# A change to a kernel

A Trainium2 kernel in raw Bass. Each change is traced through the code before it is run; then its result is given, and at the end why.

## The inputs

From the reference program:

~~~python
kernel_name = 'mk_macaron_d1_jaxref_r8_90a7e0'
_drawn_inputs = setup_inputs
def setup_inputs(seed: int=0):
    np.random.seed(seed)
    _w = jnp.asarray
    def _L0_attn_setup():
        import jax, jax.numpy as jnp
        import numpy as np
        N_HEAD = 16
        EPS = 1e-05
        ROPE_BASE = 10000.0
        key = jax.random.key(seed)
        ks = jax.random.split(key, 6)
        B, T, C = (2, 256, 128)
        s = 0.02
        return {'x': jax.random.normal(ks[0], (B, T, C), dtype=jnp.float32), 'wq': jax.random.normal(ks[1], (C, C), dtype=jnp.float32) * s, 'wk': jax.random.normal(ks[2], (C, C), dtype=jnp.float32) * s, 'wv': jax.random.normal(ks[3], (C, C), dtype=jnp.float32) * s, 'wproj': jax.random.normal(ks[4], (C, C), dtype=jnp.float32) * s, 'g_rms': jnp.ones((C // N_HEAD,), dtype=jnp.float32)}
    _L0_attn_in = _L0_attn_setup()
    def _L0_ffn_setup():
        import jax, jax.numpy as jnp
        import numpy as np
        D_MODEL, D_FF, N_EXP = (128, 512, 8)
        key = jax.random.key(seed)
        ks = jax.random.split(key, 8)
        s = lambda fan_in: 1.0 / np.sqrt(fan_in)
        x = jax.random.normal(ks[0], (4, 256, D_MODEL), dtype=jnp.float32)
        Wr = jax.random.uniform(ks[1], (N_EXP, D_MODEL), jnp.float32, -s(D_MODEL), s(D_MODEL))
        br = jax.random.uniform(ks[2], (N_EXP,), jnp.float32, -s(D_MODEL), s(D_MODEL))
        W1 = jax.random.uniform(ks[3], (N_EXP, D_FF, D_MODEL), jnp.float32, -s(D_MODEL), s(D_MODEL))
        b1 = jax.random.uniform(ks[4], (N_EXP, D_FF), jnp.float32, -s(D_MODEL), s(D_MODEL))
        W2 = jax.random.uniform(ks[5], (N_EXP, D_MODEL, D_FF), jnp.float32, -s(D_FF), s(D_FF))
        b2 = jax.random.uniform(ks[6], (N_EXP, D_MODEL), jnp.float32, -s(D_FF), s(D_FF))
        return {'x': x, 'Wr': Wr, 'br': br, 'W1': W1, 'b1': b1, 'W2': W2, 'b2': b2}
    _L0_ffn_in = _L0_ffn_setup()
    _d = {'L0_attn_x': _L0_attn_in['x'], 'L0_attn_wq': _L0_attn_in['wq'], 'L0_attn_wk': _L0_attn_in['wk'], 'L0_attn_wv': _L0_attn_in['wv'], 'L0_attn_wproj': _L0_attn_in['wproj'], 'L0_attn_g_rms': _L0_attn_in['g_rms'], 'L0_ffn_Wr': _L0_ffn_in['Wr'], 'L0_ffn_br': _L0_ffn_in['br'], 'L0_ffn_W1': _L0_ffn_in['W1'], 'L0_ffn_b1': _L0_ffn_in['b1'], 'L0_ffn_W2': _L0_ffn_in['W2'], 'L0_ffn_b2': _L0_ffn_in['b2']}
    _x0 = _d['L0_attn_x']
    _d['L0_attn_x'] = jax.random.normal(jax.random.fold_in(jax.random.key(seed), 1), (16, 256, 128), dtype=_x0.dtype)
    del _x0
    return _d
def setup_inputs(seed=0):
    import zlib
    import numpy as np
    out = dict(_drawn_inputs(seed))
    spreads = {'L0_attn_g_rms': (1.0, 0.6)}
    factors = {'L0_attn_wq': 6.196, 'L0_attn_wk': 8.0, 'L0_attn_wv': 5.443, 'L0_attn_wproj': 5.307}
    for name, (base, spread) in spreads.items():
        noise = np.random.default_rng([zlib.crc32(name.encode()), seed]).standard_normal(out[name].shape)
        drawn = base * np.exp(spread * noise) if base else spread * noise
        out[name] = jnp.asarray(drawn.astype(out[name].dtype))
    for name, factor in factors.items():
        out[name] = (out[name] * factor).astype(out[name].dtype)
    return out
~~~

## The kernel

This version passes the check below. Parts that the changes do not touch are left out, as marked.

~~~python
import concourse.bass as bass
from concourse import mybir
from contextlib import ExitStack
import numpy as np
P = 128
SEQ_TILES = 2
N_SEQ = 16
N_TILES = N_SEQ * SEQ_TILES
T = SEQ_TILES * P
N_HEAD = 16
HD = P // N_HEAD
N_EXP = 8
D_FF = 512
FC = D_FF // P
EPS = 1e-5
S_TILES = N_TILES + N_EXP - 1
N_PAIR = N_TILES // 2
CH = 4
# ... lines 19 to 25 stand in the diff
SPLIT = 3 * HD
R_QK = 8
R_V = 5
MAX_LEAD = 6
QKT_LEAD = 7
FIRST = -20
# ... lines 32 to 53 stand in the diff
CAP = N_TILES * P + P
R_X2 = 15
ROUTE_LOTS = ((0, 18), (18, 26), (26, 32))
POOL_NORM_AT = 41
POOL_LOGITS_AT = 44
NORM_AT = {56: 1}
INVERSE_AT = {43: 0, 57: 1}
LOGITS_AT = {57: 1}
HOT_AT = {46: 0, 57: 1}
PICK_AT = {47: 0, 57: 1}
SEEN_AT = {48: 0, 57: 1}
RANK_AT = {51: 0, 59: 1}
PLACE_AT = {51: 0, 59: 1}
# ... lines 67 to 77 left out
def program(nc, x, wqkvT, wpT, g_rms, wrT, br, w1T, b1, w2T, b2,
# ... lines 79 to 81 left out
    ds = bass.ds
    rows = nc.dram_tensor("rows", [N_TILES * P, ROW_STEP], F32).ap()
    slots = nc.dram_tensor("slots", [N_EXP * CAP + P, ROW], F32).ap()
    mid = nc.dram_tensor("mid", [S_TILES * P, P], F32).ap()
    mid_first = nc.dram_tensor("mid_first", [SINGLE * P, P], F32).ap()
    mid_second = nc.dram_tensor("mid_second", [SECOND * P, P], F32).ap()
    x_tiles = x.rearrange("(j p) d -> p j d", p=P)
    row_tiles = rows.rearrange("(j p) d -> p j d", p=P)
    ctx = ExitStack()
    with ctx:
        def sb(name, shape, dt=F32):
            return ctx.enter_context(nc.sbuf_tensor(name, shape, dt))
        def pb(name, shape=(P, 512), dt=F32):
            return ctx.enter_context(nc.psum_tensor(name, list(shape), dt))
        def sem(name):
            return ctx.enter_context(nc.semaphore(name))
        XX = sb("XX", [P, N_TILES, ROW_STEP])
        X, Rstd, NegMr, Id = XX[:, :, 0:P], XX[:, :, P], XX[:, :, P + 1], XX[:, :, P + 2].bitcast(I32)
        XN = sb("XN", [P, 2 * SEQ_TILES, P])
        Sent = sb("Sent", [P, ROW])
# ... lines 102 to 159 left out
        Place = sb("Place", [P, N_TILES, N_EXP])
        Mod = sb("Mod", [P, N_TILES], I32)
        Div = sb("Div", [P, N_TILES], I32)
        ModF = sb("ModF", [P, N_TILES], BF16)
        DivF = sb("DivF", [P, N_TILES], BF16)
        Col = sb("Col", [P, P, 2], BF16)
        Tile = sb("Tile", [P, S_TILES, 2], BF16)
        FromEnd = sb("FromEnd", [P, N_TILES], BF16)
        Row = sb("Row", [P, 1])
        AtCol = sb("AtCol", [P, N_PAIR, P, 2], BF16)
        AtTile = sb("AtTile", [P, N_PAIR, S_TILES, 2], BF16)
        ExpC2 = AtTile[:].rearrange("p b t i -> p (b t i)")[:, 0:S_TILES * 3 * N_EXP].rearrange("p (t x) -> p t x", x=3 * N_EXP)
        Ids = sb("Ids", [P, N_PAIR, 2, S_TILES, 2], BF16)
# ... lines 173 to 182 stand in the diff
        W1 = sb("W1", [P, N_EXP * D_FF])
        Bs = sb("Bs", [P, 2, FC])
        HsT = sb("HsT", [P, 2, FC, P])
        Ys = sb("Ys", [P, R_YS, P])
        QkRaw = sb("QkRaw", [P, 2, SEQ_TILES, 2 * P + N_EXP])
        Vg = sb("Vg", [P, R_V, SEQ_TILES, N_GRP, GH * 32 + HD + 1])
        Sq = sb("Sq", [P, 2, 2, SEQ_TILES, P])
        LgT = Sq[:].rearrange("p u q t d -> p u (q t d)")
        Ss = sb("Ss", [P, 2, SEQ_TILES * 2 * N_HEAD])
        Rr = sb("Rr", [P, 2, SEQ_TILES * 2 * N_HEAD])
        Rot = sb("Rot", [P, 2, 2, SEQ_TILES, P])
        RotB = sb("RotB", [P, 2, SEQ_TILES, P])
        Rn = sb("Rn", [P, 2, SEQ_TILES * 2 * N_HEAD, HD])
        Zero = sb("Zero", [P, HD])
        HL = sb("HL", [P, 2, 2, SEQ_TILES, N_HEAD, 4, HD], F32R)
        QkT = sb("QkT", [P, R_QK, 2, T], F32R)
        Smax = sb("Smax", [P, 2, SEQ_TILES, P])
        NmaxT = sb("NmaxT", [P, 2, T], F32R)
        YuT = sb("YuT", [P, N_GRP, T])
# ... lines 202 to 206 left out
        x_in = [sem(f"x_in{c}") for c in range(N_CHUNK)]
# ... lines 208 to 214 left out
        lgT_ps = sem("lgT_ps")
# ... lines 216 to 218 left out
        stats_done = sem("stats_done")
        tables_ready = sem("tables_ready")
        ln_var = sem("ln_var")
        ln_log = sem("ln_log")
        ln_rstd = sem("ln_rstd")
        ln_shift = sem("ln_shift")
        wr_sum = sem("wr_sum")
        unit_ready = sem("unit_ready")
        wr_centred = sem("wr_centred")
        wpT_ps = sem("wpT_ps")
        wpT_ready = sem("wpT_ready")
        wpr_ps = sem("wpr_ps")
        wpr_ready = sem("wpr_ready")
# ... lines 232 to 238 stand in the diff
        lot_ready = sem("lot_ready")
        lg_terms = sem("lg_terms")
        lg_ready = sem("lg_ready")
        offs_ready = sem("offs_ready")
        xnT_ps = sem("xnT_ps")
        xnT_ready = sem("xnT_ready")
        logits_ps = sem("logits_ps")
        totals_ready = sem("totals_ready")
        after_ready = sem("after_ready")
        counts_ps = sem("counts_ps")
        slots_ready = sem("slots_ready")
        at_col = sem("at_col")
        at_tile = sem("at_tile")
        ids_ready = sem("ids_ready")
        tok_ps = sem("tok_ps")
        tok_ready = sem("tok_ready")
        rows_out = [sem(f"rows_out{c}") for c in range(N_CHUNK)]
# ... lines 256 to 262 stand in the diff
        bs_ready = sem("bs_ready")
        xb_ready = sem("xb_ready")
        h_ps = sem("h_ps")
        hA_ready = sem("hA_ready")
# ... lines 267 to 272 stand in the diff
        lot_stats = sem("lot_stats")
        lot_terms = sem("lot_terms")
        xn_seq = sem("xn_seq")
        filled6 = sem("filled6")
        emptied6 = sem("emptied6")
        filled7 = sem("filled7")
        emptied7 = sem("emptied7")
        ss_sum = sem("ss_sum")
        ss_ready = sem("ss_ready")
        ln_ready = sem("ln_ready")
        rr_ready = sem("rr_ready")
        rot_terms = sem("rot_terms")
        rot_ready = sem("rot_ready")
# ... lines 286 to 288 left out
        max_in = [sem(f"max_in{u}") for u in range(R_QK)]
# ... lines 290 to 294 left out
        const_done = sem("const_done")
        block = ctx.enter_context(nc.Block())
        N_ALL = N_SEQ * N_GRP
        N_CONST = 16
        END = N_ALL + 5
        LOT = [None, slice(0, 2), slice(2, CH)] + [slice(CH * c, CH * c + CH) for c in range(1, N_CHUNK)]
        LN = [slice(0, N_TILES)] + LOT[1:] + [slice(a, b) for a, b in ROUTE_LOTS]
        STATS_AT = {(-3, 1)[c - 2] if c < 4 else 8 * c - 26: c + 2 for c in range(2, N_CHUNK)}
        ROOT_AT = {(-2, 2)[c - 2] if c < 4 else 8 * c - 23: c + 2 for c in range(2, N_CHUNK)}
# ... lines 304 to 314 left out
        def seq(n, lead):
            b, r = divmod(n + lead, N_GRP)
            return b if r == 0 and 0 <= b < N_SEQ else -1
# ... lines 318 to 321 left out
        use6, use7 = {}, {}
        for n in range(FIRST, END):
            for what, lead in (("yb", -5), ("nmaxT", 2), ("proj", -8)):
                if seq(n, lead) >= 0:
                    use7[what, seq(n, lead)] = len(use7) + 1
            if seq(n, -7) >= 0 or seq(n, 17) >= 0:
                use7["turn", n] = len(use7) + 1
# ... lines 329 to 333 left out
            if group(n + QKT_LEAD):
                use7["qkT", n + QKT_LEAD] = len(use7) + 1
            if n in RANK_AT:
                use6["rank", RANK_AT[n]] = len(use6) + 1
        use7["rank", len(ROUTE_LOTS) - 1] = len(use7) + 1
        rank_sems = {i: (filled6, emptied6, use6["rank", i]) for i in RANK_AT.values()}
        rank_sems[len(ROUTE_LOTS) - 1] = filled7, emptied7, use7["rank", len(ROUTE_LOTS) - 1]
        def rank_bank(i):
            return 6 if i in RANK_AT.values() else 7
        def xt_bank(n):
            return n % 2 if n < SINGLE else 0
        def y_bank(n):
            return 6 + n % 2 if n < SINGLE else 1
        def tile_expert(k, t):
# ... lines 348 to 357 stand in the diff
            return TAIL_TILE <= n < S_TILES
        def count(first, n, u):
            return len([t for t in range(first, n + 1) if t % R_YS == u])
        @block.sync
        def _(sp):
            for dst, src in ((I, ident), (Wr, wrT)):
                sp.dma_start(dst[:], src).then_inc(turn_in, 16)
            for c in range(N_CHUNK):
                a, b = c * CH, (c + 1) * CH
                sp.dma_start(X[:, a:b, :], x_tiles[:, a:b, :]).then_inc(x_in[c], 16)
            for dst, src in ((Ones, ones), (Br, br.partition_broadcast(P)), (Before, before),
                             (Rank, expert_rank), (Start, tile_start.rearrange("a t -> (a t)").partition_broadcast(P))):
                sp.dma_start(dst[:], src).then_inc(route_in, 16)
            sp.dma_start(B1rows[:], b1.rearrange("(r p) -> r p", p=P)).then_inc(b1_in, 16)
            half = N_EXP * D_FF // 2
            sp.dma_start(W1[:, 0:half], w1T[:, 0:half]).then_inc(w1_in, 16)
            sp.wait_ge(const_done, N_CONST)
            sp.wait_ge(ln_shift, 1)
            for c in range(N_CHUNK):
                a, b = c * CH, (c + 1) * CH
                sp.dma_start(row_tiles[:, a:b, :], XX[:, a:b, :]).then_inc(rows_out[c], 16)
            sp.dma_start(B2[:], b2.partition_broadcast(P)).then_inc(b2_in, 16)
# ... lines 380 to 385 stand in the diff
                sp.dma_start(Wqkv[:, 0:2 * P], wqkvT[:, 0:2 * P]).then_inc(rope_in, 16)
                sp.dma_start(Wqkv[:, 2 * P + N_EXP:3 * P + N_EXP], wqkvT[:, 2 * P:3 * P]).then_inc(rope_in, 16)
                for g in range(N_GRP):
                    for h in range(GH):
                        at = 2 * GH * HD * (g // 2) + 2 * HD * h + HD * (g % 2)
                        sp.dma_start(Wp[at:at + HD, 0:P], wpT[HD * (GH * g + h):HD * (GH * g + h + 1), :]).then_inc(wp_in, 16)
# ... lines 392 to 412 stand in the diff
            for t in range(FULL):
                fetch_tile(t)
            sp.wait_ge(sent_ready, 1)
            for e in range(N_EXP):
                first = sp.value_load(SentI[0:1, e:e + 1], min_val=0, max_val=N_EXP * CAP - P)
                sp.dma_start(slots[ds(first, P), :], Sent[:]).then_inc(sent_out, 16)
            sp.wait_ge(offs_ready, 2)
            sp.wait_ge(sent_out, 16 * (N_EXP + 1))
            sp.wait_ge(lot_out[2], 16 * (ROUTE_LOTS[2][1] - ROUTE_LOTS[2][0]))
            for t in range(FULL, S_TILES):
                fetch_tile(t)
            for u in range(R_YS):
                sp.wait_ge(y_out[u], 16 * count(S_TILES, 2 * S_TILES - 1, u))
        @block.gpsimd
        def _(pool):
            nc.gpsimd.iota(Col[:], [[1, P], [0, 2]], channel_multiplier=0, allow_small_or_imprecise_dtypes=True).then_inc(const_done, 1)
            nc.gpsimd.iota(Tile[:], [[1, S_TILES], [0, 2]], channel_multiplier=0, allow_small_or_imprecise_dtypes=True).then_inc(const_done, 1)
# ... lines 430 to 436 stand in the diff
            nc.gpsimd.iota(Region[:], [[CAP, N_EXP]], channel_multiplier=0, allow_small_or_imprecise_dtypes=True).then_inc(const_done, 1)
            nc.gpsimd.iota(Id[:], [[P, N_TILES]], channel_multiplier=1).then_inc(const_done, 1)
            nc.gpsimd.memset(Sent[:], 0.0).then_inc(const_done, 1)
            pool.wait_ge(const_done, 12)
            nc.gpsimd.iota(Sent[:, P + 2:P + 3].bitcast(I32), [[0, 1]], base=N_TILES * P, channel_multiplier=0).then_inc(const_done, 1)
# ... lines 442 to 447 stand in the diff
                u = t % R_XS
                if t >= R_XS:
                    pool.wait_ge(y_ready, t - R_XS + 1)
# ... lines 451 to 460 stand in the diff
                pool.indirect_dma_start(
                    slots, bass.IndirectOffsetOnAxis(ap=SlotI[:, j:j + 1], axis=0),
                    XX[:, j, 0:ROW], None,
                    bounds_check=N_EXP * CAP - 1, oob_is_err=False).then_inc(lot_out[i], 16)
            def scatter(t):
                n = S_TILES + t
                pool.wait_ge(y_ready, n + 1)
                pool.indirect_dma_start(
                    out, bass.IndirectOffsetOnAxis(ap=Xs2[:, t % R_X2, P + 2:P + 3].bitcast(I32), axis=0),
                    Ys[:, n % R_YS, :], None,
                    bounds_check=N_TILES * P - 1, oob_is_err=False).then_inc(y_out[n % R_YS], 16)
            def fetch(j):
                whole, tiles = (mid_first, SINGLE) if j < GROUPS[0] else (mid_second, SECOND) if j < GROUPS[1] else (mid, S_TILES)
                pool.indirect_dma_start(
                    X[:, j, :], None, whole,
                    bass.IndirectOffsetOnAxis(ap=SlotI[:, j:j + 1], axis=0),
                    bounds_check=tiles * P - 1, oob_is_err=False).then_inc(mid_in[lot(j)], 16)
            def lot_layernorm(i):
# ... lines 479 to 483 left out
                else:
                    pool.wait_ge(stats_done, N_CHUNK + r.stop // SEQ_TILES)
# ... lines 486 to 521 left out
            def split(b):
# ... lines 523 to 525 left out
                if b >= 2:
                    pool.wait_ge(filled7, use7["qkT", N_GRP * (b - 2) + N_GRP - 1])
                n = SEQ_TILES * N_HEAD
                if b >= len(HIGH_TILE):
                    for qk, slots in HIGH:
                        hl = HL[:, u, qk].rearrange("p t h s d -> p (t h) s d")
                        last = nc.gpsimd.tensor_tensor(hl[:, :, slots, :],
# ... lines 533 to 541 left out
            def lot_logits():
# ... lines 543 to 546 left out
                pool.wait_ge(emptied7, use7["proj", r.stop // SEQ_TILES - 1])
# ... lines 548 to 551 left out
            def step(n):
                if STATS_AT.get(n - 1, 0) >= POOL_LOTS:
                    lot_layernorm(STATS_AT[n - 1])
                if seq(n, 16) >= 0:
                    rope(seq(n, 16), 0)
                if seq(n, 11) > 0:
                    split(seq(n, 11))
                if seq(n, 14) >= 0:
                    rope(seq(n, 14), 1)
                for j in GATHER_AT.get(n, ()):
                    fetch(j)
                if n == POOL_NORM_AT:
                    lot_layernorm(N_LOT + 1)
                if n == POOL_LOGITS_AT:
                    lot_logits()
                if n == DRAIN_AT:
                    nc.gpsimd.drain()
# ... lines 569 to 589 stand in the diff
                for j in range(*ROUTE_LOTS[i]):
                    place(i, j)
            nc.gpsimd.drain()
            last = list(range(*ROUTE_LOTS[2]))
            for t in range(S_TILES):
                for _ in range(2):
                    if t > LAST["place"] and last:
                        place(2, last.pop(0))
                scatter(t)
        @block.tensor
        def _(pe):
            def turn_chunk(c):
                pe.wait_ge(x_in[c], 16)
# ... lines 603 to 607 left out
            def logits(r):
# ... lines 609 to 612 left out
                last.then_inc(lgT_ps, 1)
# ... lines 614 to 618 left out
            def totals():
                pe.wait_ge(totals_ready, 1)
                pe.wait_ge(after_ready, 1)
                first, second, every = (Seen[:, j - 1, :] for j in GROUPS)
                nc.tensor.matmul(PS[:, 3, 0:2 * N_EXP], Ones[:], Seen[:, GROUPS[0] - 1:GROUPS[1]:GROUPS[1] - GROUPS[0], :], start=True, stop=True)
                nc.tensor.matmul(PS[:, 3, 2 * N_EXP:3 * N_EXP], Ones[:], every, start=True, stop=True)
                nc.tensor.matmul(PS[:, 3, 3 * N_EXP:4 * N_EXP], Before[:], first, start=True, stop=True)
                for at, ahead, own in ((4, first, second), (5, second, every)):
                    nc.tensor.matmul(PS[:, 3, at * N_EXP:(at + 1) * N_EXP], After, ahead, start=True, stop=False)
# ... lines 628 to 648 left out
            def experts(k):
                K0 = k * S_TILES
                def x_transpose(t):
                    n = K0 + t
                    pe.wait_ge(xr_ready, n + 1)
                    if n >= SINGLE:
# ... lines 655 to 671 left out
                def down(t):
# ... lines 673 to 676 left out
                    if n >= SINGLE:
                        pe.wait_ge(y_ready, n)
                    elif n >= 2:
                        pe.wait_ge(y_ready, n - 1)
                    for c in range(FC):
                        last = nc.tensor.matmul(PS[:, y_bank(n), 0:P], HsT[:, n % 2, c, :],
                                                W2[:, ds(e * D_FF + c * P, P)], start=(c == 0), stop=(c == FC - 1))
# ... lines 684 to 686 left out
                for t in range(S_TILES + 1):
# ... lines 688 to 705 left out
                    if not k:
# ... lines 707 to 710 left out
                        for n in RAMP_PE.get(t, ()):
                            step(n)
            def fill_const(count):
                for _ in range(count):
                    nc.tensor.matmul(PS[:, 7, :], Col[:, :, 0], Col[:].rearrange("p c i -> p (c i)").unsqueeze(1).to_broadcast([P, 2, 2 * P]),
                                     start=True, stop=True)
            def project_qkv(b, tt):
                if tt == 0:
                    pe.wait_ge(emptied7, use7["turn", N_GRP * b - 17])
# ... lines 720 to 723 left out
            def qk_transpose(m):
                b, g = divmod(m, N_GRP)
# ... lines 726 to 729 left out
                before7 = [k for k, v in use7.items() if v == use7["qkT", m] - 1]
                if before7 and before7[0][0] != "qkT":
                    pe.wait_ge(emptied7, use7["qkT", m] - 1)
# ... lines 733 to 737 left out
            def max_scores(m, pair):
                if pair == 0:
                    pe.wait_ge(emptied7, use7["qkT", m])
# ... lines 741 to 749 left out
                for tt in range(SEQ_TILES):
                    for h in (2 * pair, 2 * pair + 1):
                        rows = slice(32 * h, 32 * h + SPLIT)
                        last = nc.tensor.matmul(PS[:, max_bank(m, pair) + h % 2, tt * T:(tt + 1) * T],
                                                QkT[rows, m % R_QK, 0, tt * P:(tt + 1) * P],
                                                QkT[rows, m % R_QK, 1, :], start=True, stop=True)
                last.then_inc(smax_ps, 1)
            def max_transpose(b):
                pe.wait_ge(smax_ready, 2 * N_GRP * (b + 1))
                if not group(N_GRP * b - 2 + MAX_LEAD):
                    pe.wait_ge(emptied7, use7["nmaxT", b] - 1)
# ... lines 761 to 763 left out
            def scores(m):
                b, g = divmod(m, N_GRP)
                pe.wait_ge(max_in[m % R_QK], 16 * (m // R_QK + 1))
# ... lines 767 to 769 left out
                for c in range(SEQ_TILES):
                    for h in range(GH):
                        rows = slice(32 * h, 32 * h + SPLIT + 1)
                        last = nc.tensor.matmul(PS[:, score_bank(m, h // 2) + h % 2, c * T:(c + 1) * T],
                                                QkT[rows, m % R_QK, 1, c * P:(c + 1) * P],
                                                QkT[rows, m % R_QK, 0, :], start=True, stop=True)
                last.then_inc(score_ps, 1)
            def values(m):
                b, g = divmod(m, N_GRP)
# ... lines 779 to 783 left out
                for c in range(SEQ_TILES):
                    for h in range(GH):
                        at = (GH * 32 + HD + 1) * g + 32 * h - (HD + 1) * (g % 2)
                        last = nc.tensor.matmul(PS[32 * h:32 * h + 32, 6, 0:T], weights[:, c, at:at + 32], Pt[:, m % 2, h, c, :],
# ... lines 788 to 790 left out
            def y_transpose(b):
                pe.wait_ge(emptied6, use6["yu", 2 * b + 1])
                for tt in range(SEQ_TILES):
                    for p in range(2):
                        at = (2 * tt + p) * P
                        last = nc.tensor.transpose(PS[:, 7, at:at + P], YuT[:, (2 * b + p) % N_GRP, tt * P:(tt + 1) * P], I[:])
                last.then_inc(filled7, 1)
            def turn(n):
# ... lines 799 to 801 left out
                if b >= 0:
                    pe.wait_ge(emptied7, use7["yb", b])
# ... lines 804 to 810 left out
            def project(b):
                pe.wait_ge(emptied7, use7["turn", N_GRP * b + 7])
                for tt in range(SEQ_TILES):
                    last = nc.tensor.matmul(PS[:, 7, tt * (P + N_EXP):(tt + 1) * (P + N_EXP)], YnT[:, tt * P:(tt + 1) * P], Wp[:],
                                            start=True, stop=True)
                last.then_inc(filled7, 1)
            def wp_turn():
                pe.wait_ge(wp_in, 16 * N_HEAD)
                pe.wait_ge(y_ready, SINGLE)
                nc.tensor.transpose(PS[:, 7, 0:P], Wp[:, 0:P], I[:]).then_inc(wpT_ps, 1)
            def wp_router():
                pe.wait_ge(rope_in, 16 * 5)
                pe.wait_ge(wr_centred, 2)
                pe.wait_ge(wpT_ready, 1)
                nc.tensor.matmul(PS[:, 7, P:P + N_EXP], WpT[:], WrC, start=True, stop=True).then_inc(wpr_ps, 1)
            def step(n):
                if group(n):
# ... lines 828 to 833 stand in the diff
                    for key in (("yb", seq(n, -5)), ("nmaxT", seq(n, 2)), ("proj", seq(n, -8)), ("turn", n), ("qkT", n + QKT_LEAD)):
                        if key in use7:
                            pe.wait_ge(emptied7, use7[key] - 1)
                            break
                if seq(n, -5) >= 0:
                    y_transpose(seq(n, -5))
                if seq(n, 2) >= 0:
                    max_transpose(seq(n, 2))
                if seq(n, -8) >= 0:
                    project(seq(n, -8))
                if ("turn", n) in use7:
                    turn(n)
                if group(n - 1):
# ... lines 847 to 857 left out
            pe.wait_ge(const_done, 1)
# ... lines 859 to 867 left out
            logits(0)
            turn_chunk(6)
            turn_chunk(7)
            turn_logits(0)
            logits(1)
            pe.wait_ge(route_in, 16 * 5)
            pe.wait_ge(b1_in, 16)
            nc.tensor.transpose(PS[:, 4, 0:N_EXP * FC], B1rows[:], I[0:N_EXP * FC, 0:N_EXP * FC]).then_inc(b1_ps, 1)
            turn_logits(1)
            fill_const(14)
            totals()
            fill_const(22)
            invert()
# ... lines 881 to 887 stand in the diff
        @block.scalar
        def _(act):
            def copy(dst, src):
                return nc.scalar.activation(dst, src, ACT.Copy)
            def inverse_deviation(i):
                r = LN[i]
                act.wait_ge(ln_var, i + 1)
                nc.scalar.activation(LnVar[:, r], Var[:, r], ACT.Ln).then_inc(ln_log, 1)
                act.wait_ge(ln_log, i + 1)
                nc.scalar.activation(Rstd[:, r], LnVar[:, r], ACT.Exp, scale=-0.5).then_inc(ln_rstd, 1)
                if 1 <= i <= N_LOT:
                    nc.scalar.activation(Std[:, r], LnVar[:, r], ACT.Exp, scale=0.5).then_inc(std_ready, 1)
            def chunk_copy(c):
                act.wait_ge(xnT_ps, c + 1)
                copy(XT[:, c, :], PS[:, TURN_BANKS[c % len(TURN_BANKS)], :]).then_inc(xnT_ready, 1)
            def logits_copy(r):
                act.wait_ge(lgT_ps, r + 1)
                copy(LgT[:, r, :], PS[:, LGT_BANKS[r], :]).then_inc(lgT_ready, 1)
            def ids():
                act.wait_ge(at_tile, 1)
                act.wait_ge(const_done, N_CONST)
                nc.scalar.activation(Ids[:, :, 1, :, :], AtTile[:], ACT.Copy, scale=Row[:, 0:1]).then_inc(ids_ready, 1)
            def experts(k):
# ... lines 911 to 927 left out
                def w_copy(t):
# ... lines 929 to 932 left out
                    copy(Ws[:, n % R_WS, :], W1[:, ds(e * D_FF, D_FF)]).then_inc(ws_ready, 1)
# ... lines 934 to 938 left out
                def run():
                    x_evacuate(0)
                    for t in range(S_TILES):
# ... lines 942 to 954 left out
                            for n in DRAIN_SECOND.get(t, ()):
                                step(n)
                        else:
                            if t == WP_TURN:
                                act.wait_ge(wpT_ps, 1)
                                copy(WpT[:], PS[:, 7, 0:P]).then_inc(wpT_ready, 1)
                            if t in INVERSE_TILE:
                                inverse_deviation(INVERSE_TILE[t])
                            for n in RAMP_ACT.get(t, ()):
                                step(n)
                            if t in HIGH_TILE:
                                high(HIGH_TILE[t])
                return begin, run
# ... lines 968 to 973 stand in the diff
            def yu_copy(j):
                b = j // 2
                act.wait_ge(filled6, use6["yu", j])
                if b >= 2:
                    act.wait_ge(filled7, use7["yb", b - 2])
                copy(YuT[:, j % N_GRP, :], PS[:, 6, 0:T]).then_inc(emptied6, 1)
            def max_copy(b):
                act.wait_ge(filled7, use7["nmaxT", b])
                if b >= 2:
                    act.wait_ge(score_ps, N_GRP * (b - 1))
                nc.scalar.activation(NmaxT[:, b % 2, :], PS[:, 7, 0:T], ACT.Copy, bias=-1.0, scale=-1.0).then_inc(emptied7, 1)
            def turn_copy(n):
                b, c = seq(n, -7), seq(n, 17)
                act.wait_ge(filled7, use7["turn", n])
# ... lines 988 to 993 left out
                last.then_inc(emptied7, 1)
            def qkv_copy(b, tt):
# ... lines 996 to 1005 left out
                copy(Vg[:, b % R_V, tt, :, 0:GH * 32].rearrange("p k (h r) -> p k h r", r=32)[:, :, :, 0:HD],
                     PS[:, 6, 2 * P + N_EXP:3 * P + N_EXP].rearrange("p (k h d) -> p k h d", k=N_GRP, d=HD)).then_inc(emptied6, 1)
            def qkT_copy(m):
                act.wait_ge(filled7, use7["qkT", m])
                if m >= R_QK:
                    act.wait_ge(score_ps, m - R_QK + 1)
                copy(QkT[:, m % R_QK].rearrange("p q t -> p (q t)"), PS[:, 7, :]).then_inc(emptied7, 1)
# ... lines 1013 to 1020 left out
            def high(b):
                u, n = b % 2, SEQ_TILES * N_HEAD
                act.wait_ge(rn_ready, b + 1)
                for qk, slots in HIGH:
                    hl = HL[:, u, qk].rearrange("p t h s d -> p (t h) s d")
                    last = copy(hl[:, :, slots, :], Rn[:, u, n * qk:n * qk + n].unsqueeze(2).to_broadcast([P, n, 2, HD]))
                last.then_inc(hi_ready, 1)
            def step(n):
# ... lines 1029 to 1032 left out
                if ("turn", n) in use7:
# ... lines 1034 to 1054 left out
            for c in range(6, N_CHUNK):
# ... lines 1056 to 1071 left out
        def _(dve):
# ... lines 1073 to 1082 left out
            def moments(i):
# ... lines 1084 to 1086 left out
                else:
                    dve.wait_ge(stats_done, N_CHUNK + (r.stop // SEQ_TILES if i else 0))
# ... lines 1089 to 1153 left out
            def tile_experts(a, b, into):
# ... lines 1155 to 1158 left out
                return ts_(into[:, a:b], ExpF[:, a:b], float(N_EXP - 1), None, ALU.min)
# ... lines 1160 to 1164 left out
            def lot_logits(i):
                r = slice(*ROUTE_LOTS[i])
                row_shift(i + 1)
                dve.wait_ge(emptied7, use7["proj", r.stop // SEQ_TILES - 1])
# ... lines 1169 to 1217 left out
            def route():
# ... lines 1219 to 1252 left out
                dve.wait_ge(const_done, N_CONST)
# ... lines 1254 to 1268 left out
                dve.wait_ge(tok_ps, 1)
                link(nc.vector.tensor_copy(TokLo[:], PS[:, 3, S_TILES:2 * S_TILES]))
                link(nc.vector.scalar_tensor_tensor(out=TokF[:], in0=PS[:, 3, 0:S_TILES], scalar=-float(P), in1=TokLo[:],
                                                    op0=ALU.mult, op1=ALU.add))
                ts_(TokI[:], TokF[:], float(N_TILES * P), None, ALU.add).then_inc(tok_ready, 1)
                link(nc.vector.tensor_reduce(ExpF[:], ExpC2, AX, ALU.add))
                link(nc.vector.tensor_copy(ExpI[:], ExpF[:]))
                ts_(ExpI[:], ExpI[:], N_EXP - 1, None, ALU.bitwise_and).then_inc(slots_ready, 1)
                dve.wait_ge(b1_ready, 1)
                dve.wait_ge(b2_in, 16)
                ts_(B2[:], B2[:], 0.5, None, ALU.mult).then_inc(b2_ready, 1)
                dve.wait_ge(b2_ready, 1)
            def experts(k):
# ... lines 1282 to 1289 stand in the diff
                        ALU.mult, ALU.add).then_inc(xr_ready, 1)
                def load(t):
                    n = K0 + t
                    e = dve.value_load(tile_expert(k, t), min_val=0, max_val=N_EXP - 1)
                    if n >= 2:
                        dve.wait_ge(hA_ready, n - 1)
                        dve.wait_ge(hB_ready, relus(n - 1))
                    nc.vector.tensor_copy(Bs[:, n % 2, :], B1T[:, ds(e * FC, FC)]).then_inc(bs_ready, 1)
                    xs = Xs2[:, t % R_X2, 0:P] if k else Xs[:, t % R_XS, 0:P]
                    tt_(xs, xs, B2[:, ds(e * P, P)], ALU.add).then_inc(xb_ready, 1)
                def relu(t):
                    n = K0 + t
                    dve.wait_ge(h_ps, n + 1)
                    dve.wait_ge(bs_ready, n + 1)
                    if n >= 2:
                        dve.wait_ge(y_ps, n - 1)
                    for c in range(2, FC):
                        last = ts_(HsT[:, n % 2, c, :], PS[:, h_bank(n) + 1, (c - 2) * P:(c - 1) * P],
                                   Bs[:, n % 2, c:c + 1], 0.0, ALU.add, ALU.max)
                    last.then_inc(hB_ready, 1)
                def output(t):
                    n = K0 + t
                    dve.wait_ge(y_ps, n + 1)
# ... lines 1313 to 1319 stand in the diff
                    nc.vector.scalar_tensor_tensor(out=Ys[:, n % R_YS, :], in0=PS[:, y_bank(n), 0:P], scalar=0.5, in1=xs,
                                                   op0=ALU.mult, op1=ALU.add).then_inc(y_ready, 1)
                scale(0)
                scale(1)
                load(0)
                for t in range(S_TILES + 1):
                    if not k and tail(t):
                        maxima(t - TAIL_TILE, 0)
                    elif t < S_TILES:
                        relu(t)
                    if t + 2 < S_TILES:
                        scale(t + 2)
                    if t + 1 < S_TILES:
# ... lines 1333 to 1341 left out
                    else:
# ... lines 1343 to 1347 left out
                        if t in NORM_TILE:
                            reload(NORM_TILE[t])
                            layernorm(NORM_TILE[t])
                        for n in RAMP_DVE.get(t, ()):
                            step(n)
                        if t == LOW_TILE:
# ... lines 1354 to 1372 left out
            def xn(b):
                dve.wait_ge(ln_rstd, lot(SEQ_TILES * b) + 1)
                if b >= 2:
                    dve.wait_ge(filled7, use7["turn", N_GRP * (b - 2) - 17])
# ... lines 1377 to 1405 left out
            def maxima(m, pair):
                b, g = divmod(m, N_GRP)
                dve.wait_ge(smax_ps, 2 * m + pair + 1)
                if b >= 2:
                    dve.wait_ge(filled7, use7["nmaxT", b - 2])
# ... lines 1411 to 1414 left out
            def y_normalise(b):
                dve.wait_ge(filled7, use7["yb", b])
# ... lines 1417 to 1419 left out
                if b >= 1:
                    dve.wait_ge(filled7, use7["turn", N_GRP * (b - 1) + 7])
                tt_(Yn[:].rearrange("p t (n j d) -> p (t n) j d", j=2, d=HD), yb[:, :, :, 0:HD],
                    Rden[:].unsqueeze(3).to_broadcast([P, SEQ_TILES * N_HEAD // 2, 2, HD]), ALU.mult)\
                    .then_inc(emptied7, 1)
            def residual(b):
                dve.wait_ge(filled7, use7["proj", b])
                xs = X[:, SEQ_TILES * b:SEQ_TILES * (b + 1), :]
# ... lines 1428 to 1430 left out
                tt_(xs, ps[:, :, 0:P], xs, ALU.add)
                tt_(lg, ps[:, :, P:P + N_EXP], lg, ALU.add).then_inc(emptied7, 1)
                dve.wait_ge(emptied7, use7["proj", b])
# ... lines 1434 to 1506 left out
            for c in range(N_CHUNK):
# ... lines 1508 to 1521 left out
def kernel(**inputs):
# ... lines 1523 to 1558 left out
    return r.results[0]["out"].reshape(N_SEQ, T, P)
~~~

## The check

Each version is built for the chip and then run in the instruction-level simulator with its race detector on. The run must end, and the outputs must be finite and agree with the reference within bounds. A version can fail by a data race, a semaphore race, a deadlock, NaN or inf, wrong values, a read of memory that it has not written, or a refusal by the build. The simulator fills memory that was never written with NaN and refuses most reads of bytes that still belong to an earlier tile.

## Change 1, to the kernel above

~~~diff
--- before.py
+++ after.py
@@ -19,7 +19,8 @@
 N_CHUNK = N_TILES // CH
 GH = 4
 N_GRP = N_HEAD // GH
-R_XS = 7
+R_XS = 15
+FIRST_XS = 7
 R_WS = 3
 R_YS = 6
 LEAD = 5
@@ -32,22 +33,24 @@
 GROUPS = (8, 16, N_TILES)
 SINGLE, SECOND = GROUPS[0] + N_EXP - 1, GROUPS[1] + N_EXP - 1
 TAIL_TILE = S_TILES - 6
-RAMP_PE = {23: (-19, -18, -17), 24: (-16,), 25: (-15, -14), 26: (-13,), 27: (-12,), 28: (-11, -10), 31: (-9,), 32: (-8, -7)}
+RAMP_PE = {22: (-19, -18, -17), 23: (-16,), 24: (-15, -14), 25: (-13,), 26: (-12,), 27: (-11, -10), 29: (-9,), 31: (-8, -7)}
 RAMP_ACT = dict(RAMP_PE)
-RAMP_DVE = {22: (-20,), 25: (-19, -18, -17, -16), 26: (-15, -14, -13), 29: (-12, -11), 30: (-10, -9), 32: (-8, -7)}
-RAMP_POOL = {24: (-20, -19, -18, -17, -16), 26: (-15, -14), 28: (-13, -12), 29: (-11, -10), 33: (-9, -8, -7), 34: (-6, -5), 36: (-4,),
+RAMP_DVE = {21: (-20,), 24: (-19, -18, -17, -16), 25: (-15, -14, -13), 27: (-12, -11), 28: (-10,), 29: (-9,), 31: (-8,), 32: (-7,)}
+RAMP_POOL = {23: (-20, -19, -18, -17, -16), 25: (-15, -14), 27: (-13, -12), 28: (-11, -10), 32: (-9, -8), 33: (-7,), 34: (-6, -5), 36: (-4,),
              37: (-3,), 38: (-2, -1)}
 for RAMP_X in (RAMP_PE, RAMP_ACT, RAMP_DVE):
     RAMP_X.update({t: (t - S_TILES,) for t in range(TAIL_TILE, S_TILES)})
 RAMP_END = 0
-NORM_TILE = {20: 1, 23: 2, 28: 3}
-INVERSE_TILE = {21: 1, 24: 2, 29: 3}
-HIGH_TILE = {30: 0, 33: 1}
-LOW_TILE = 31
+NORM_TILE = {19: 1, 22: 2, 26: 3}
+INVERSE_TILE = {20: 1, 23: 2, 27: 3}
+HIGH_TILE = {28: 0, 33: 1}
+LOW_TILE = 30
+COPY_TILE = {SINGLE + 2: 0, SECOND + 3: 1}
+NMAX_TILE = S_TILES - 4
 TABLES_TILE = 12
 WP_TURN, WP_ROUTER = SINGLE + 1, SINGLE + 2
-EARLY_LOADS = {15: (0,), 16: (1,), 17: (2,), 19: (3,), 20: (4,), 21: (5,), 23: (6,), 24: (7,), 26: (8,), 28: (9,), 30: (10,), 31: (11,),
-               33: (12,), 34: (13,), 35: (14,), 36: (15,)}
+EARLY_LOADS = {15: (0, 1), 16: (2,), 17: (3,), 18: (4,), 19: (5,), 20: (6,), 21: (7,), 24: (8,), 26: (9,), 28: (10,), 30: (11,),
+               32: (12,), 33: (13,), 34: (14,), 35: (15,)}
 N_LOT = 1 + N_CHUNK
 ROW = P + 3
 ROW_STEP = P + 16
@@ -173,10 +176,10 @@
         TokLo = sb("TokLo", [P, S_TILES])
         TokF = sb("TokF", [P, S_TILES])
         TokI = sb("TokI", [P, S_TILES], I32)
-        Xs = sb("Xs", [P, R_XS, ROW])
         Xs2 = AtCol[:].rearrange("p b d i -> p (b d i)").bitcast(F32)[:, 0:R_X2 * ROW].rearrange("p (u r) -> p u r", r=ROW)
         Xr = sb("Xr", [P, 2, P])
         Pt = sb("Pt", [P, 2, GH, SEQ_TILES, T])
+        Xs = Pt[:].rearrange("p u h c t -> p (u h c t)")[:, 0:R_XS * ROW].rearrange("p (u x) -> p u x", x=ROW)
         XT = Pt[:].rearrange("p u h c t -> p (u h c t)").rearrange("p (c x) -> p c x", c=N_CHUNK)
         XsT = sb("XsT", [P, 2, P])
         Ws = sb("Ws", [P, R_WS, D_FF])
@@ -232,7 +235,7 @@
         std_ready = sem("std_ready")
         logit_in = sem("logit_in")
         xr_ready = sem("xr_ready")
-        x2_in = [sem(f"x2_in{u}") for u in range(R_X2)]
+        x_tile_in = [sem(f"x_tile_in{u}") for u in range(R_X2)]
         sent_out = sem("sent_out")
         sent_ready = sem("sent_ready")
         lot_out = [sem(f"lot_out{i}") for i in range(len(ROUTE_LOTS))]
@@ -256,7 +259,6 @@
         b1_ps = sem("b1_ps")
         b1_ready = sem("b1_ready")
         b2_ready = sem("b2_ready")
-        xs_in = [sem(f"xs_in{u}") for u in range(R_XS)]
         ws_ready = sem("ws_ready")
         xsT_ps = sem("xsT_ps")
         xsT_ready = sem("xsT_ready")
@@ -267,6 +269,7 @@
         hB_ready = sem("hB_ready")
         y_ps = sem("y_ps")
         y_ready = sem("y_ready")
+        copied = [sem(f"copied{i}") for i in range(2)]
         y_kept = [sem(f"y_kept{u}") for u in range(R_YS)]
         y_out = [sem(f"y_out{u}") for u in range(R_YS)]
         mid_in = [sem(f"mid_in{i}") for i in range(N_LOT + 1)]
@@ -348,10 +351,8 @@
             return (Exp2I if k and t >= FULL else ExpI)[0:1, t:t + 1]
         def h_bank(n):
             return 4 if tail(n) else 2 + 2 * (n % 2)
-        def copies(s):
-            return 1 + (s < SECOND) + (s < SINGLE)
-        def kept(n, u):
-            return sum(copies(s) for s in range(n + 1) if s % R_YS == u)
+        def first_loads(u):
+            return len(range(u, S_TILES, R_XS))
         def relus(n):
             return n - min(max(n - TAIL_TILE, 0), S_TILES - TAIL_TILE)
         def tail(n):
@@ -380,6 +381,11 @@
             sp.dma_start(W1[:, half:], w1T[:, half:]).then_inc(w1_in, 16)
             for a in (0, half):
                 sp.dma_start(W2[:, a:a + half], w2T[:, a:a + half]).then_inc(w2_in, 16)
+            def maxima_rows(b):
+                sp.wait_ge(emptied7, use7["nmaxT", b])
+                for g in range(N_GRP):
+                    sp.dma_start(QkT[SPLIT:P:32, (N_GRP * b + g) % R_QK, 0, :].bitcast(F32),
+                                 NmaxT[g:P:32, b % 2, :].bitcast(F32)).then_inc(max_in[(N_GRP * b + g) % R_QK], 16)
             def late_loads():
                 for dst, src in ((G8, g_rms.partition_broadcast(P)), (Cos, rope_cos), (Sin, rope_sin)):
                     sp.dma_start(dst[:], src).then_inc(rope_in, 16)
@@ -392,21 +398,27 @@
                 sp.dma_start(slots[N_EXP * CAP:N_EXP * CAP + P, :], Sent[:]).then_inc(sent_out, 16)
             for s in range(S_TILES):
                 sp.wait_ge(y_ready, s + 1)
-                for into in (mid_first, mid_second, mid)[3 - copies(s):]:
-                    sp.dma_start(into[s * P:(s + 1) * P, :], Ys[:, s % R_YS, :]).then_inc(y_kept[s % R_YS], 16)
+                into = mid_first if s < SINGLE else mid_second if s < SECOND else mid
+                sp.dma_start(into[s * P:(s + 1) * P, :], Ys[:, s % R_YS, :]).then_inc(y_kept[s % R_YS], 16)
+                if s in COPY_TILE:
+                    tiles, whole, more = ((SINGLE, mid_first, mid_second), (SECOND, mid_second, mid))[COPY_TILE[s]]
+                    for u in range(R_YS):
+                        sp.wait_ge(y_kept[u], 16 * count(0, tiles - 1, u))
+                    if COPY_TILE[s]:
+                        sp.wait_ge(copied[0], 16)
+                    sp.dma_start(more[0:tiles * P, :], whole).then_inc(copied[COPY_TILE[s]], 16)
+                if s == NMAX_TILE:
+                    maxima_rows(0)
                 if s == LATE_LOADS:
                     late_loads()
-            for b in range(N_SEQ):
-                sp.wait_ge(emptied7, use7["nmaxT", b])
-                for g in range(N_GRP):
-                    sp.dma_start(QkT[SPLIT:P:32, (N_GRP * b + g) % R_QK, 0, :].bitcast(F32),
-                                 NmaxT[g:P:32, b % 2, :].bitcast(F32)).then_inc(max_in[(N_GRP * b + g) % R_QK], 16)
+            for b in range(1, N_SEQ):
+                maxima_rows(b)
             def fetch_tile(t):
                 n = S_TILES + t
                 if t >= R_X2:
                     sp.wait_ge(y_out[(n - R_X2) % R_YS], 16 * count(S_TILES, n - R_X2, (n - R_X2) % R_YS))
                 first = sp.value_load(OffI[0:1, t:t + 1], min_val=0, max_val=N_EXP * CAP)
-                sp.dma_start(Xs2[:, t % R_X2, :], slots[ds(first, P), :]).then_inc(x2_in[t % R_X2], 16)
+                sp.dma_start(Xs2[:, t % R_X2, :], slots[ds(first, P), :]).then_inc(x_tile_in[t % R_X2], 16)
             sp.wait_ge(offs_ready, 1)
             for i in range(2):
                 sp.wait_ge(lot_out[i], 16 * (ROUTE_LOTS[i][1] - ROUTE_LOTS[i][0]))
@@ -430,7 +442,6 @@
             nc.gpsimd.memset(XX[:, :, ROW:ROW_STEP], 0.0).then_inc(const_done, 1)
             nc.gpsimd.iota(FromEnd[:], [[-1, N_TILES]], base=N_TILES, channel_multiplier=0, allow_small_or_imprecise_dtypes=True).then_inc(const_done, 1)
             nc.gpsimd.iota(Row[:], [[0, 1]], channel_multiplier=1, allow_small_or_imprecise_dtypes=True).then_inc(const_done, 1)
-            nc.gpsimd.memset(Xs[:], 0.0).then_inc(const_done, 1)
             nc.gpsimd.memset(Smax[:], 0.0).then_inc(const_done, 1)
             nc.gpsimd.memset(HL[:, :, :, :, :, 3, :].rearrange("p u q t h d -> p (u q t h) d").bitcast(F32), 0.0).then_inc(const_done, 1)
             nc.gpsimd.memset(Vg[:], 0.0).then_inc(const_done, 1)
@@ -442,6 +453,8 @@
             nc.gpsimd.memset(Vg[:].rearrange("p u t k c -> p (u t k) c")[:, :, 0:GH * 32]
                              .rearrange("p n (h r) -> p n h r", r=32)[:, :, :, HD:HD + 1], 1.0).then_inc(const_done, 1)
             nc.gpsimd.memset(Zero[:], 0.0).then_inc(const_done, 1)
+            pool.wait_ge(lgT_ps, 2)
+            nc.gpsimd.memset(Xs, 0.0).then_inc(const_done, 1)
             nc.gpsimd.memset(HL[:, :, 1, :, :, 3, 0:1].rearrange("p u t h d -> p u (t h) d").bitcast(F32), 1.0).then_inc(const_done, 1)
             pool.wait_ge(const_done, N_CONST)
             def gather(t):
@@ -451,10 +464,10 @@
                 pool.indirect_dma_start(
                     Xs[:, u, 0:P + 2], None, rows,
                     bass.IndirectOffsetOnAxis(ap=TokI[:, t:t + 1], axis=0),
-                    bounds_check=N_TILES * P - 1, oob_is_err=False).then_inc(xs_in[u], 16)
+                    bounds_check=N_TILES * P - 1, oob_is_err=False).then_inc(x_tile_in[u], 16)
             def stored(tiles):
                 for u in range(R_YS):
-                    pool.wait_ge(y_kept[u], 16 * kept(tiles - 1, u))
+                    pool.wait_ge(y_kept[u], 16 * count(0, tiles - 1, u))
             def place(i, j):
                 if j == ROUTE_LOTS[i][0]:
                     pool.wait_ge(lot_ready, i + 1)
@@ -569,21 +582,26 @@
             pool.wait_ge(tok_ready, 1)
             for c in range(N_CHUNK):
                 pool.wait_ge(rows_out[c], 16)
-            for t in range(R_XS):
+            for t in range(FIRST_XS):
                 gather(t)
+            ahead = list(range(FIRST_XS, S_TILES))
             for t in range(S_TILES):
-                if t + R_XS < S_TILES:
-                    gather(t + R_XS)
+                pool.wait_ge(y_ready, t + 1)
+                for _ in range(1 + t % 2 if t < SINGLE else t >= SECOND - 1):
+                    if ahead:
+                        gather(ahead.pop(0))
                 for j in EARLY_LOADS.get(t, ()):
                     if j == 0:
                         stored(SINGLE)
                         pool.wait_ge(tables_ready, 1)
                     if j == GROUPS[0]:
                         stored(SECOND)
+                        pool.wait_ge(copied[0], 16)
                     fetch(j)
                 for n in RAMP_POOL.get(t, ()):
                     step(n)
             stored(S_TILES)
+            pool.wait_ge(copied[1], 16)
             for n in range(RAMP_END, END):
                 step(n)
             for i in range(2):
@@ -828,6 +846,8 @@
                     scores(n)
                 if n in RANK_AT:
                     rank(RANK_AT[n])
+                if n == 0:
+                    pe.wait_ge(y_ready, S_TILES)
                 if group(n + MAX_LEAD) and n >= 0:
                     max_scores(n + MAX_LEAD, 0)
                 if not group(n + MAX_LEAD):
@@ -881,7 +901,6 @@
             fill_const(18)
             pe.wait_ge(w2_in, 16 * 2)
             experts(0)
-            pe.wait_ge(y_ready, S_TILES)
             for n in range(RAMP_END, TAIL):
                 step(n)
             experts(1)
@@ -968,6 +987,8 @@
             def exps(m, pair):
                 if pair == 0:
                     act.wait_ge(score_ps, m + 1)
+                    if m == 0:
+                        act.wait_ge(y_ready, S_TILES)
                 nc.scalar.activation(Pt[:, m % 2, 2 * pair:2 * pair + 2, :, :].rearrange("p h c t -> p (h c t)"),
                                      PS[:, score_bank(m, pair):score_bank(m, pair) + 2, :].rearrange("p h t -> p (h t)"),
                                      ACT.Exp, bias=1.0).then_inc(exp_ready, 1)
@@ -1282,8 +1303,8 @@
                 K0 = k * S_TILES
                 def scale(t):
                     n = K0 + t
-                    u, ring, sems, xs = (t % R_X2, R_X2, x2_in, Xs2) if k else (t % R_XS, R_XS, xs_in, Xs)
-                    dve.wait_ge(sems[u], 16 * (t // ring + 1))
+                    u, xs, loads = (t % R_X2, Xs2, first_loads(t % R_X2) + t // R_X2 + 1) if k else (t % R_XS, Xs, t // R_XS + 1)
+                    dve.wait_ge(x_tile_in[u], 16 * loads)
                     if n >= 2:
                         dve.wait_ge(xsT_ps, n - 1)
                     ts_(Xr[:, n % 2, :], xs[:, u, 0:P], xs[:, u, P:P + 1], xs[:, u, P + 1:P + 2],
@@ -1313,7 +1334,7 @@
                     dve.wait_ge(xb_ready, n + 1)
                     if n >= R_YS:
                         if n - R_YS < S_TILES:
-                            dve.wait_ge(y_kept[n % R_YS], 16 * kept(n - R_YS, n % R_YS))
+                            dve.wait_ge(y_kept[n % R_YS], 16 * count(0, n - R_YS, n % R_YS))
                         else:
                             dve.wait_ge(y_out[n % R_YS], 16 * count(S_TILES, n - R_YS, n % R_YS))
                     xs = Xs2[:, t % R_X2, 0:P] if k else Xs[:, t % R_XS, 0:P]
~~~

### Trace

1. Hunks in order.
- Constants: `R_XS` 7→15, new `FIRST_XS = 7`, shifted RAMP, NORM, INVERSE, HIGH and LOW tables, new `COPY_TILE`, `NMAX_TILE`, new `EARLY_LOADS`.
- Buffers: `Xs` loses its own SBUF tensor and becomes a view of `Pt`, which `XT` also views.
- Semaphores: `x2_in` and `xs_in` merge into `x_tile_in` (15); `copied` (2) is added.
- Helpers: `copies` and `kept` go; `first_loads` comes.
- Sync queue: `maxima_rows(b)`; one store per tile into `mid_first`, `mid_second` or `mid`; DRAM-to-DRAM copies on `copied`; `maxima_rows(0)` at s=35.
- Pool setup: `memset(Xs[:], 0.0)` is removed from the early group; `wait_ge(lgT_ps, 2)` and `memset(Xs, 0.0)` are added before the last HL memset.
- Pool: gather semaphore, `stored`, and a gather loop paced by `y_ready`.
- PE: the `y_ready` wait moves into `step` at n=0. ACT: `exps` waits for `y_ready` at m=0. DVE: `scale` and `output` counts.

2. Sizes. `N_TILES` = 32, `S_TILES` = 39, `SINGLE` = 15, `SECOND` = 23. The `Xs` view needs 15·131 = 1965 words per partition; `Pt` holds 2·4·2·256 = 4096. The view fits, and SBUF shrinks by the old `Xs`.

3. Pool setup, with `const_done` counted by hand. Lines 430 to 436 of the old file all stand in the hunk, so nothing there is hidden. Old order of increments: Col 1, Tile 2, XX 3, FromEnd 4, Row 5, Xs 6, Smax 7, HL zeros 8, Vg zeros 9, Region 10, Id 11, Sent 12. Then comes `pool.wait_ge(const_done, 12)`, followed by the Sent iota 13, Vg ones 14, Zero 15, HL ones 16, and `pool.wait_ge(const_done, N_CONST)` with `N_CONST = 16`. The old counts match exactly, so the sixteen increments on Pool supply the whole total.

4. The same count after the change. Col 1, Tile 2, XX 3, FromEnd 4, Row 5, Smax 6, HL zeros 7, Vg zeros 8, Region 9, Id 10, Sent 11. The next Pool instruction is still `pool.wait_ge(const_done, 12)`. Is that line altered? It lies between the hunks at old 430–436 and old 442. The first ends with offset +11, and the second starts at old 442, new 453, also +11, so the lines between are unchanged. The twelfth increment would be the Sent iota, which stands behind the wait on the same queue, and the moved Xs memset stands later still.

5. Can another engine supply the missing increment? Every printed `.then_inc(const_done, 1)` is in the Pool block, and Pool's own sixteen already equal `N_CONST`. An extra increment elsewhere would have let the old waits for 12 and 16 pass before Pool's writes were complete, defeating both waits; no printed line outside Pool has one. Some parts of other engines are left out, but the exact old total leaves no room for it. Pool waits for 12 while the counter stops at 11.

6. What stalls behind it. On Sync, `sp.wait_ge(const_done, N_CONST)` precedes the row stores, so `rows_out` never rises. On ACT, `ids()` waits for `N_CONST`; on DVE, `route()` does. PE therefore lacks tokens and experts never run. PE's `const_done` ≥ 1 passes, so logits may run, but nothing on that path adds to `const_done`. No engine releases Pool.

7. Remaining places: the new `wait_ge(lgT_ps, 2)`. It orders the `Xs` zeroing after the PE reads of `XT` in the two `logits` calls. Those need `x_in`, turned chunks and copies by ACT; the printed lines need only `const_done` ≥ 1. On its own it forms no printed cycle, though lines 859 to 867 are left out.

8. Gather pacing. Seven gathers start; t=0..14 adds 1 on even and 2 on odd trips, 8 + 14 = 22, reaching tile 28. From t=22 one per trip adds 29 at t=22 up to 38 at t=31. `scale(29)` is issued at DVE trip 27, needing the gather issued after `y_ready` 23, which tile 22 supplies. Tile 15 reuses slot 0 and waits for `y_ready` ≥ 1. This pacing closes without a cycle.

9. `x_tile_in` totals. In the first pass slots 0 to 8 get 3 loads and slots 9 to 14 get 2, which `first_loads(u)` returns. The second pass waits for that plus `t // 15 + 1`: u=0, t=0 gives 64; u=14, t=14 gives 48. The increments match. First-pass load r of a slot waits for `t // 15 + 1`, also matching.

10. Stores and copies. Each tile now adds 16 once to `y_kept[s % 6]`, and `count(0, n, u)` counts one per tile. At s=17 the copy waits for tiles 0 to 14, then moves 15·128 rows into `mid_second`; at s=26 it waits for tiles 0 to 22 and `copied[0]`, then fills `mid`. Pool waits for `copied[0]` before `fetch(8)` and for `copied[1]` before `step(0)`. Fetches 8 to 15 read `mid_second`, complete by then.

11. `Pt` reuse. Group 0's `exps` waits for `y_ready` ≥ 39 before overwriting the `Xs` view; later ACT work follows it in FIFO order. DVE's last read of `Xs` is in `output(38)`, which raises `y_ready` to 39. That reuse is closed.

12. Weighing. The shortfall of one on `const_done` is met during setup on every schedule: Pool holds at 12 with 11 available. No printed race, NaN or wrong value comes earlier. The forecast is a deadlock at Pool's early wait, with Sync, ACT and DVE held behind it.

Verdict before the run: it deadlocks (chance of passing: 3 in 100).

### Result

The version deadlocked.

~~~text
DeadlockException: Deadlock detected!
simulate(): machine quiescent with 16 timeline(s) still parked — deadlock:
  Core 0: PL waits for an instruction of its own.
  Core 0: PL is stuck at I-987 (Iota, kernel.py:452): const_done (Sem245) is 11 and must be >= 
~~~

## Trying a fix

Step 4 found it. The message names Pool's own Sent iota, `const_done` at 11; its cut bound is the 12 of `pool.wait_ge(const_done, 12)`. The removed early `memset(Xs[:], 0.0)` was the sixth of the twelve. The bound must become 11, since the new memset belongs behind `lgT_ps`.

~~~diff
--- before.py
+++ after.py
@@ -449,5 +449,5 @@
             nc.gpsimd.iota(Id[:], [[P, N_TILES]], channel_multiplier=1).then_inc(const_done, 1)
             nc.gpsimd.memset(Sent[:], 0.0).then_inc(const_done, 1)
-            pool.wait_ge(const_done, 12)
+            pool.wait_ge(const_done, 11)
             nc.gpsimd.iota(Sent[:, P + 2:P + 3].bitcast(I32), [[0, 1]], base=N_TILES * P, channel_multiplier=0).then_inc(const_done, 1)
             nc.gpsimd.memset(Vg[:].rearrange("p u t k c -> p (u t k) c")[:, :, 0:GH * 32]
~~~

The eleven writes before the wait include the Sent, Vg and HL zeros that later Pool writes overlap, so 11 still orders them. Sent iota, Vg ones, Zero, Xs and HL ones then bring the total to 16, matching `N_CONST`. The `lgT_ps` wait needs only early PE work on the printed lines. The remaining risk is a fault in the shifted ramp or the `Pt` and PSUM reuse that the stall hid. A pass is likely. Chance of passing: 83 in 100.

The patched version stopped with an error in the simulator.

~~~text
RuntimeError: Attempt to update semaphore #135 x_tile_in0 but it's being used by a software dma
~~~

### A second try, on top of the first

The run shows the first fault gone: Pool's setup completes, and a second fault that the stall hid now shows. The message names #135, `x_tile_in0`, claimed by a software DMA. Pool's `gather` raises it by `indirect_dma_start`; the refused update is likely the Sync `dma_start` of `fetch_tile(0)`. The merge of `xs_in` and `x2_in` set this off. The second pass needs semaphores that only Sync's DMAs raise. Fifteen new ones would follow #245, `const_done`, to 260, past the 256 on the core, of which some are reserved. `x_in` and `rows_out` are eight each, raised by Sync once, to 16, on the printed lines. Fifteen of them serve, so slot loads are counted from 16: `16 * (t // R_X2 + 2)`. Other printed DMA semaphores keep to one issuer.

~~~diff
--- before.py
+++ after.py
@@ -260,4 +260,5 @@
         b1_ready = sem("b1_ready")
         b2_ready = sem("b2_ready")
+        x2_in = (x_in + rows_out)[:R_X2]
         ws_ready = sem("ws_ready")
         xsT_ps = sem("xsT_ps")
@@ -352,6 +353,4 @@
         def h_bank(n):
             return 4 if tail(n) else 2 + 2 * (n % 2)
-        def first_loads(u):
-            return len(range(u, S_TILES, R_XS))
         def relus(n):
             return n - min(max(n - TAIL_TILE, 0), S_TILES - TAIL_TILE)
@@ -419,5 +418,5 @@
                     sp.wait_ge(y_out[(n - R_X2) % R_YS], 16 * count(S_TILES, n - R_X2, (n - R_X2) % R_YS))
                 first = sp.value_load(OffI[0:1, t:t + 1], min_val=0, max_val=N_EXP * CAP)
-                sp.dma_start(Xs2[:, t % R_X2, :], slots[ds(first, P), :]).then_inc(x_tile_in[t % R_X2], 16)
+                sp.dma_start(Xs2[:, t % R_X2, :], slots[ds(first, P), :]).then_inc(x2_in[t % R_X2], 16)
             sp.wait_ge(offs_ready, 1)
             for i in range(2):
@@ -1304,6 +1303,6 @@
                 def scale(t):
                     n = K0 + t
-                    u, xs, loads = (t % R_X2, Xs2, first_loads(t % R_X2) + t // R_X2 + 1) if k else (t % R_XS, Xs, t // R_XS + 1)
-                    dve.wait_ge(x_tile_in[u], 16 * loads)
+                    u, sems, xs, loads = (t % R_X2, x2_in, Xs2, t // R_X2 + 2) if k else (t % R_XS, x_tile_in, Xs, t // R_XS + 1)
+                    dve.wait_ge(sems[u], 16 * loads)
                     if n >= 2:
                         dve.wait_ge(xsT_ps, n - 1)
~~~

Gathers keep `x_tile_in`; Sync fetches use only Sync's semaphores, so no software-owned one is updated. The early `x_in` and `rows_out` increments are consumed before `offs_ready` and `lot_out` release the first fetch, so borrowing races with no printed wait. Slot reuse follows `y_out`, and the waits are 32, 48 and 64. The total of semaphores stays the same. A left-out increment of `x_in` or a fault later in the second pass could still fail it. Chance of passing: 86 in 100.

The patched version passed the check.

The pass confirms that the lowered wait and the split between Pool's and Sync's semaphores cure both faults in the simulator; it was not run on a chip. The patch gives up the merge, but adds no semaphore. That nothing left out raises `x_in` was a guess. The first forecast's "needs only early PE work" is false: as step 7 says, the `lgT_ps` wait also needs ACT's copies.

## Why change 1 failed

Before the change, the early `Xs` memset was the sixth of twelve increments ahead of `pool.wait_ge(const_done, 12)`, so the wait was exact. The rule comes from the code: a wait above what can be added before it on its own queue, with no other contributor, never ends. A chip would hang too (not run): the Trainium skill's page on debugging hangs lists unsatisfiable semaphore waits as a cause.

The second fault has its own rule, which comes from the simulator's refusal: a semaphore in use by a software DMA may not be updated by another kind of issuer, even when the totals agree. Pool's `indirect_dma_start` is a software DMA, and the Sync queue's `dma_start` is a hardware one. Before the change `xs_in` was raised only by Pool and `x2_in` only by Sync, which kept the two kinds apart. The message does not name the refused update: that it is the `dma_start` of `fetch_tile` is inferred from the printed lines, and the pass with separate semaphores agrees. What a chip does with a shared one was not run.

The trace in hindsight. The forecast of a deadlock was right. Steps 3 and 4 decided it.

Step 5 inferred, with parts of other engines left out, that nothing else raises `const_done`; the stuck value shows that nothing else had raised it when the machine stopped. Step 7 left lines 859 to 867 open. The patched version keeps `pool.wait_ge(lgT_ps, 2)` and passes, so that wait forms no cycle there.

Step 9 compared the totals of the merged `x_tile_in` and did not ask which kind of DMA raises it. The deadlock hid that fault, and the first try's run brought it out. The patched version keeps step 9's counts for the first pass and replaces those of the second, so no run tests the second-pass totals. The gather pacing, the copies on `copied` and the `Pt` reuse of steps 8, 10 and 11 stand in the patched version, which passes with them; no run tests any of them alone.

To carry over. When an instruction that raises a counting semaphore is removed or moved in its queue, recount the increments ahead of every intermediate wait on that semaphore, not only the total: here 16 still matched `N_CONST`, while the wait for 12 had only 11 ahead of it. When two semaphores are merged, check who raises each as well as the counts: here Pool's software DMAs and Sync's DMAs came to share `x_tile_in`.
